# A change to a kernel

A Trainium2 kernel in raw Bass. Each change is traced through the code before it is run; then its result is given, and at the end why.

## The inputs

From the reference program:

~~~python
kernel_name = 'mk_xattn_seq_d2_seqx_r2_2a613f'
~~~

The reference program's inputs, by name, type and shape:

~~~text
x: float32 [2, 2048, 512]
ctx_1024: float32 [2, 77, 512]
mask_BxSxS2_ik0: int32 [2, 2048, 77]
L0_xattn_Wq: float32 [512, 512]
L0_xattn_bq: float32 [512]
L0_xattn_Wk: float32 [512, 512]
L0_xattn_bk: float32 [512]
L0_xattn_Wv: float32 [512, 512]
L0_xattn_bv: float32 [512]
L1_xattn_W_qkv: float32 [1536, 512]
L1_xattn_b_qkv: float32 [1536]
L1_xattn_W_o: float32 [512, 512]
L1_xattn_b_o: float32 [512]
L1_xattn_ln_gamma: float32 [512]
L1_xattn_ln_beta: float32 [512]
~~~

## The kernel

This version passes the check below. Parts that the changes do not touch are left out, as marked.

~~~python
from contextlib import ExitStack
import concourse.bass as bass
from concourse import mybir
F32 = mybir.dt.float32
F32R = mybir.dt.float32r
I32 = mybir.dt.int32
ALU = mybir.AluOpType
ACT = mybir.ActivationFunctionType
AX_X = mybir.AxisListType.X
BATCH, SEQ, DIM, KEYS = 2, 2048, 512, 77
HEADS = 16
HEAD_DIM = DIM // HEADS
P = 128
CH = DIM // P
GROUP_HEADS = P // HEAD_DIM
TILES = 4
BLOCK = TILES * P
BLOCKS = BATCH * SEQ // BLOCK
UNITS = BLOCKS * CH
GCOLS = GROUP_HEADS * KEYS
KC = 3
KROWS = -(-GCOLS // KC)
KSTART = [min(c * KROWS, GCOLS - KROWS) for c in range(KC)]
NEG = -1000000000.0
LN_EPS = 1e-05
SCALE = 1.0 / float(HEAD_DIM) ** 0.5
FIRST = 4
# ... lines 28 to 33 stand in the diff
        def sb(name, shape, dt=F32, stack=ctx):
            return stack.enter_context(nc.sbuf_tensor(name, shape, dt))
        def sem(name):
            return ctx.enter_context(nc.semaphore(name))
        with ExitStack() as prep:
            raw0 = sb("raw0", [P, CH, DIM], F32, prep)
            raw1 = sb("raw1", [P, CH, DIM], F32, prep)
            raw2 = sb("raw2", [P, CH, DIM], F32, prep)
            raw3 = sb("raw3", [P, CH, DIM], F32, prep)
            v1_h = sb("v1_h", [KEYS, BATCH, DIM], F32R, prep)
            v1_l = sb("v1_l", [KEYS, BATCH, DIM], F32R, prep)
            k0T = sb("k0T", [P, CH, BATCH * KEYS], F32, prep)
            v0T = sb("v0T", [P, CH, BATCH * KEYS], F32, prep)
# ... lines 47 to 59 stand in the diff
        wo_l = sb("wo_l", [P, CH, DIM], F32R)
        a0 = sb("a0", [P, CH, BATCH * KEYS])
        c0 = sb("c0", [P, BATCH * KEYS])
        u_h = sb("u_h", [KEYS, BATCH, DIM], F32R)
        u_l = sb("u_l", [KEYS, BATCH, DIM], F32R)
        v0_h = sb("v0_h", [KEYS, BATCH, DIM], F32R)
        v0_l = sb("v0_l", [KEYS, BATCH, DIM], F32R)
        kd_h = sb("kd_h", [P, BATCH, CH, GCOLS], F32R)
# ... lines 68 to 84 stand in the diff
        stat0 = sb("stat0", [P, 3, TILES])
        p0_h = sb("p0_h", [KEYS, 2, BLOCK], F32R)
        p0_l = sb("p0_l", [KEYS, 2, BLOCK], F32R)
        q_h = sb("q_h", [P, 2, BLOCK], F32R)
        q_l = sb("q_l", [P, 2, BLOCK], F32R)
        mx = sb("mx", [P, 2, TILES, GROUP_HEADS])
        sm = sb("sm", [P, 2, TILES, GROUP_HEADS])
        rc = sb("rc", [P, 2, TILES, GROUP_HEADS])
        bn6 = sb("bn6", [P, TILES, 6])
        both = sb("both", [P, TILES, 3])
        diff = sb("diff", [P, TILES])
        within = sb("within", [P, TILES])
        between = sb("between", [P, TILES])
        ve = sb("ve", [P, TILES])
        rs = sb("rs", [P, TILES])
        nb = sb("nb", [P, TILES])
        bank = [ctx.enter_context(nc.psum_tensor(f"bank{n}", [P, 512], F32)) for n in range(8)]
        ps_q, ps_s, ps_t, ps_pv, ps_out, ps_0 = bank[0], bank[1:3], bank[3:5], bank[5], bank[6], bank[7]
# ... lines 103 to 109 stand in the diff
        mm_v0, mm_u, mm_k1T, mm_v1T, mm_v1 = sem("mm_v0"), sem("mm_u"), sem("mm_k1T"), sem("mm_v1T"), sem("mm_v1")
        k0T_ready, v0T_ready, k1T_ready, v1T_ready = sem("k0T_ready"), sem("v0T_ready"), sem("k1T_ready"), sem("v1T_ready")
        wq_h_ready, wo_h_ready, u_h_ready, v1_h_ready = sem("wq_h_ready"), sem("wo_h_ready"), sem("u_h_ready"), sem("v1_h_ready")
        a0_ready, c0_ready, bq0_ready, u_ready, v0o_ready = sem("a0_ready"), sem("c0_ready"), sem("bq0_ready"), sem("u_ready"), sem("v0o_ready")
        v0_h_ready, v0_ready, kd_h_ready, kd_ready = sem("v0_h_ready"), sem("v0_ready"), sem("kd_h_ready"), sem("kd_ready")
        v1_ready, wq_ready, wo_ready = sem("v1_ready"), sem("wq_ready"), sem("wo_ready")
        ident_zero, ident_ready, kd_zero, vd_zero, const_ready = sem("ident_zero"), sem("ident_ready"), sem("kd_zero"), sem("vd_zero"), sem("const_ready")
        q_done, s_done, t_done, pv_done, out_done = sem("q_done"), sem("s_done"), sem("t_done"), sem("pv_done"), sem("out_done")
        l0_done, p0t_done = sem("l0_done"), sem("p0t_done")
        qh_ready, exp_done, pth_ready, cth_ready = sem("qh_ready"), sem("exp_done"), sem("pth_ready"), sem("cth_ready")
        xh_ready, exp0_done, p0h_ready, z_done = sem("xh_ready"), sem("exp0_done"), sem("p0h_ready"), sem("z_done")
        ql_ready, max_done, sub_done, sum_done, rcp_done = sem("ql_ready"), sem("max_done"), sem("sub_done"), sem("sum_done"), sem("rcp_done")
        ptl_ready, ctl_ready, y_done, bn_done, nb_done = sem("ptl_ready"), sem("ctl_ready"), sem("y_done"), sem("bn_done"), sem("nb_done")
        both_done, diff_done, within_done, between_done, var_done = sem("both_done"), sem("diff_done"), sem("within_done"), sem("between_done"), sem("var_done")
        neg0_done, kept0_done = sem("neg0_done"), sem("kept0_done")
        add0_done, sel0_done, max0_done, sub0_done = sem("add0_done"), sem("sel0_done"), sem("max0_done"), sem("sub0_done")
        sum0_done, rcp0_done, prob0_done, p0l_ready = sem("sum0_done"), sem("rcp0_done"), sem("prob0_done"), sem("p0l_ready")
        prob_done, xl_ready = sem("prob_done"), sem("xl_ready")
        rs_done, gamma_done, beta_done = sem("rs_done"), sem("gamma_done"), sem("beta_done")
        def units(i, k):
            return TURN * i + k
        def tiles(i, k, t):
            return TILES * TURN * i + TILES * k + t
        def chunks(i, k, c):
            return KC * TURN * i + KC * k + c
        def blocks(i, b):
            return 2 * i + b
        def wait(eng, semaphore, count):
            if not (type(count) is int and count <= 0):
                eng.wait_ge(semaphore, count)
        def unit_exists(i, k):
            return type(i) is not int or 0 <= k < UNITS
        def block_exists(i, b):
            return type(i) is not int or 0 <= b < BLOCKS
# ... lines 144 to 151 left out
        def part3(a_h, a_l, b_h, b_l):
            return ((a_h, b_h), (a_l, b_h), (a_h, b_l))
        def f32(ap):
            return ap.bitcast(F32)
        def wide(ap, n):
            return ap.unsqueeze(2).to_broadcast([ap.shape[0], ap.shape[1], n])
        block = ctx.enter_context(nc.Block())
        @block.sync
        def _(sp):
            sp.dma_start(ctxT_sb[:], ctxT.rearrange("(c p) k -> p c k", p=P)).then_inc(ld_ctx, 16)
# ... lines 162 to 175 stand in the diff
            for part, blocks_of in ((v1_h, vd_h), (v1_l, vd_l)):
                for c in range(KC):
                    done = KSTART[c] if c == 0 else KSTART[c - 1] + KROWS
                    while done < KSTART[c] + KROWS:
                        head, key = divmod(done, KEYS)
                        m = min(KEYS - key, KSTART[c] + KROWS - done)
                        r = done - KSTART[c]
                        own = slice(head * HEAD_DIM, (head + 1) * HEAD_DIM)
# ... lines 184 to 188 left out
            def next_inputs(i, b):
                if not block_exists(i, b + 1):
                    return
                j = i + (b + 1) // 2
                wait(sp, xl_ready, CH * blocks(i, b + 1))
# ... lines 194 to 219 stand in the diff
        def _(pool):
            def x_rest(i, b, c):
                if not block_exists(i, b):
                    return
                wait(pool, xh_ready, CH * blocks(i, b) + c + 1)
                nc.gpsimd.tensor_tensor(x_l[:, c], x_raw[:, c], f32(x_h[:, c]), ALU.subtract).then_inc(xl_ready, 1)
# ... lines 226 to 229 left out
            nc.gpsimd.memset(minus_half[:], -0.5).then_inc(const_ready, 1)
            for part in (kd_h, kd_l):
                nc.gpsimd.memset(f32(part[:]), 0.0).then_inc(kd_zero, 1)
            for c in range(CH):
                x_rest(0, 0, c)
            for part in (vd_h, vd_l):
# ... lines 236 to 253 stand in the diff
                m = TILES * blocks(i, b) + t
                wait(pool, z_done, m + 1)
                nc.gpsimd.tensor_tensor(y[:, t], y[:, t], rows_sb[:, 0], ALU.mult).then_inc(gamma_done, 1)
                wait(pool, gamma_done, m + 1)
                nc.gpsimd.tensor_tensor(y[:, t], y[:, t], rows_sb[:, 1], ALU.add).then_inc(beta_done, 1)
            def step(i, k):
# ... lines 260 to 280 stand in the diff
        @block.scalar
# ... lines 282 to 300 stand in the diff
                    return
                wait(act, sub0_done, blocks(i, b) + 1)
                wait(act, p0t_done, blocks(i, b))
                nc.scalar.activation(e0[:], m0[:], ACT.Exp).then_inc(exp0_done, 1)
            def round_p0(i, b):
                if not block_exists(i, b):
                    return
                wait(act, p0t_done, blocks(i, b) + 1)
                nc.scalar.activation(p0_h[:, b % 2], ps_0[0:KEYS, :], ACT.Copy).then_inc(p0h_ready, 1)
            def round_q(i, k):
                if not unit_exists(i, k):
                    return
                wait(act, q_done, units(i, k) + 1)
                nc.scalar.activation(q_h[:, k % 2], ps_q[:], ACT.Identity,
# ... lines 315 to 326 stand in the diff
            leave(bank[5:7], mm_k1T, k1T, 4, k1T_ready)
            leave(bank[3:5], mm_v1T, v1T, 5, v1T_ready)
            round_p0(0, 0)
            for b in range(BATCH):
                act.wait_ge(mm_v1, b + 1)
                nc.scalar.activation(v1_h[:, b], bank[5 + b][0:KEYS, :], ACT.Copy).then_inc(v1_h_ready, 1)
# ... lines 333 to 339 stand in the diff
                wait(act, sub_done, tiles(i, k, t) + 1)
                nc.scalar.activation(prob[:, k % 2, t], prob[:, k % 2, t], ACT.Exp, scale=SCALE).then_inc(exp_done, 1)
            def round_pt(i, k, c):
                if not unit_exists(i, k):
                    return
                if type(i) is int and k == 0 and c == 0:
                    act.wait_ge(vd_placed, 16 * 12)
                wait(act, t_done, chunks(i, k, c) + 1)
                nc.scalar.activation(pt_h[:, c], ps_t[c % 2][0:KROWS, :], ACT.Copy).then_inc(pth_ready, 1)
            def round_ct(i, k):
# ... lines 350 to 386 stand in the diff
            def layer0_scores(i, b):
                if not block_exists(i, b):
                    return
# ... lines 390 to 406 stand in the diff
                nc.vector.tensor_tensor(m0[:], m0[:], wide(stat0[:, 0], KEYS), ALU.subtract).then_inc(sub0_done, 1)
            def layer0_probs(i, b):
                if not block_exists(i, b):
                    return
                n = blocks(i, b)
                wait(dve, exp0_done, n + 1)
                nc.vector.reduce_sum(stat0[:, 1], e0[:], AX_X).then_inc(sum0_done, 1)
                wait(dve, sum0_done, n + 1)
                nc.vector.reciprocal(stat0[:, 2], stat0[:, 1]).then_inc(rcp0_done, 1)
                wait(dve, rcp0_done, n + 1)
                nc.vector.tensor_tensor(e0[:], e0[:], wide(stat0[:, 2], KEYS), ALU.mult).then_inc(prob0_done, 1)
# ... lines 418 to 431 left out
            for h in range(2):
                dve.wait_ge(mm_a0, h + 1)
                nc.vector.tensor_copy(a0[:, 2 * h:2 * h + 2].rearrange("p c k -> p (c k)"),
                                      bank[3 + h][:, 0:2 * BATCH * KEYS]).then_inc(a0_ready, 1)
            dve.wait_ge(mm_c0, 1)
            nc.vector.tensor_copy(c0[:], ps_0[:, 0:BATCH * KEYS]).then_inc(c0_ready, 1)
            dve.wait_ge(c0_ready, 1)
# ... lines 439 to 450 stand in the diff
            for b in range(BATCH):
                dve.wait_ge(v0o_ready, b + 1)
                nc.vector.tensor_copy(v0_h[:, b], v0o[:, b]).then_inc(v0_h_ready, 1)
            for b in range(BATCH):
                dve.wait_ge(v0_h_ready, b + 1)
                nc.vector.tensor_tensor(v0_l[:, b], v0o[:, b], f32(v0_h[:, b]), ALU.subtract).then_inc(v0_ready, 1)
# ... lines 457 to 462 left out
            for h in range(GROUP_HEADS):
                own, at = slice(h * HEAD_DIM, (h + 1) * HEAD_DIM), slice(h * KEYS, (h + 1) * KEYS)
                dve.wait_ge(kd_h_ready, h + 1)
                nc.vector.tensor_tensor(kd_l[own, :, :, at], k1T[own].rearrange("p c (b k) -> p b c k", b=BATCH),
                                        f32(kd_h[own, :, :, at]), ALU.subtract).then_inc(kd_ready, 1)
            p0_rest(0, 0)
            for b in range(BATCH):
# ... lines 470 to 492 stand in the diff
                wait(dve, pth_ready, chunks(i, k, c) + 1)
                nc.vector.tensor_tensor(pt_l[:, c], ps_t[c % 2][0:KROWS, :], f32(pt_h[:, c]),
                                        ALU.subtract).then_inc(ptl_ready, 1)
            def ct_rest(i, k):
# ... lines 497 to 564 stand in the diff
        def _(pe):
            def project(banks, weights, moving, made):
                for e in range(CH):
                    for c in range(CH):
                        mm = nc.tensor.matmul(banks[e // 2][:, (e % 2) * BATCH * KEYS:(e % 2 + 1) * BATCH * KEYS],
                                              weights[:, c, e * P:(e + 1) * P], moving[:, c],
                                              start=(c == 0), stop=(c == CH - 1))
                    if e % 2:
                        mm.then_inc(made, 1)
            def to_rows(banks, src, made):
                for b in range(BATCH):
                    for e in range(CH):
# ... lines 577 to 593 stand in the diff
                wait(pe, prob0_done, blocks(i, b) + 1)
                for t in range(TILES):
                    mm = nc.tensor.transpose(ps_0[0:KEYS, t * P:(t + 1) * P], e0[:, t], ident[:])
                mm.then_inc(p0t_done, 1)
            def query(i, k, first, last):
                if not unit_exists(i, k):
                    return
                b, g = k // CH, k % CH
                own = slice(g * P, (g + 1) * P)
# ... lines 603 to 617 stand in the diff
            def scores(i, k, t):
                if not unit_exists(i, k):
                    return
                b, g = k // CH, k % CH
                if t == 0:
                    wait(pe, ql_ready, units(i, k) + 1)
                wait(pe, sub_done, tiles(i, k, t) - 1)
                own = slice(t * P, (t + 1) * P)
                for m, (w, v) in enumerate(part3(q_h[:, k % 2, own], q_l[:, k % 2, own], kd_h[:, b % 2, g], kd_l[:, b % 2, g])):
                    mm = nc.tensor.matmul(ps_s[t % 2][:, 0:GCOLS], w, v, start=(m == 0), stop=(m == 2))
                mm.then_inc(s_done, 1)
            def transposes(i, k, c):
                if not unit_exists(i, k):
                    return
                if c == 0:
                    wait(pe, prob_done, tiles(i, k, TILES))
                wait(pe, ptl_ready, chunks(i, k, c) - (0, 2, 1)[c])
                for t in range(TILES):
                    mm = nc.tensor.transpose(ps_t[c % 2][0:KROWS, t * P:(t + 1) * P],
                                             prob[:, k % 2, t, KSTART[c]:KSTART[c] + KROWS], ident[:])
                mm.then_inc(t_done, 1)
# ... lines 639 to 649 left out
            def output(i, b, t):
                if not block_exists(i, b):
                    return
                own = slice(t * P, (t + 1) * P)
                wait(pe, y_done, TILES * blocks(i, b) + t)
                for m, (w, v) in enumerate(part3(p0_h[:, b % 2, own], p0_l[:, b % 2, own], v0_h[:, b % 2], v0_l[:, b % 2])):
                    nc.tensor.matmul(ps_out[:], w, v, start=(m == 0), stop=False)
# ... lines 657 to 663 stand in the diff
            pe.wait_ge(ld_w0k, 16)
            project(bank[1:3], raw0, ctxT_sb, mm_k0T)
            pe.wait_ge(ld_w0q, 16)
            pe.wait_ge(k0T_ready, CH)
            project(bank[3:5], raw1, k0T, mm_a0)
            pe.wait_ge(bq0_ready, 1)
            for c in range(CH):
# ... lines 671 to 687 stand in the diff
            project(bank[5:7], raw0, ctxT_sb, mm_k1T)
            transpose0(0, 0)
            pe.wait_ge(v0o_ready, BATCH)
            pe.wait_ge(ld_w1v, 16)
            project(bank[3:5], raw1, ctxT_sb, mm_v1T)
            pe.wait_ge(wq_ready, CH)
            pe.wait_ge(u_ready, BATCH)
            query(0, 0, 0, 3 * CH + 3)
            pe.wait_ge(k1T_ready, CH)
            pe.wait_ge(v1T_ready, CH)
            to_rows(bank[5:7], v1T, mm_v1)
            pe.wait_ge(kd_ready, GROUP_HEADS)
# ... lines 700 to 730 stand in the diff
def kernel(**inputs):
    import numpy as np
# ... lines 733 to 740 left out
    arrays = {
# ... lines 742 to 746 left out
        "w1q": w_qkv[:DIM].T, "w1k": w_qkv[DIM:2 * DIM].T, "w1v": w_qkv[2 * DIM:].T, "w1o": arr("L1_xattn_W_o").T,
        "cols": np.stack(by_channel).reshape(6, CH, P).transpose(2, 0, 1).reshape(P, 6 * CH),
        "rows": np.concatenate([arr("L1_xattn_ln_gamma"), arr("L1_xattn_ln_beta"), arr("L1_xattn_b_o")]),
    }
    arrays = {"in_" + n: np.ascontiguousarray(a) for n, a in arrays.items()}
# ... lines 752 to 758 stand in the diff
~~~

## The check

Each version is built for the chip and then run in the instruction-level simulator with its race detector on. The run must end, and the outputs must be finite and agree with the reference within bounds. A version can fail by a data race, a semaphore race, a deadlock, NaN or inf, wrong values, a read of memory that it has not written, or a refusal by the build. The simulator fills memory that was never written with NaN and refuses most reads of bytes that still belong to an earlier tile. The race detector takes semaphore waits and drains, with what follows from them, as order. Queue order serves between TensorE's matmuls and transposes, except in the row-tile case below; on another engine it does not order a compute instruction's write after an earlier compute instruction's read, whatever the distance. It also counts as data races, when nothing orders them, two engines on one PSUM bank and 32-partition quadrant, reads included; two matmuls from different row tiles of one tiling mode into one bank and quadrant; and two Pool instructions in which different Q7 cores both read or both write the same 16 partitions, the cores being counted from each operand's start partition. A wait on an engine's compute instruction covers its earlier compute instructions. Most reads of SBUF or PSUM bytes last written under another tensor's name are refused, padding included.

## Change 1, to the kernel above

~~~diff
--- before.py
+++ after.py
@@ -28,6 +28,7 @@
 TURN = 2 * CH
 TURNS = 3
 LOOP_END = FIRST + TURN * TURNS
+SP_TURNS = 2
 STEPS = UNITS + 4
 def xattn_kernel(nc, xT, x, mask, ctxT, w0k, w0q, w0v, w1q, w1k, w1v, w1o, cols, rows, out):
     with ExitStack() as ctx:
@@ -47,13 +48,15 @@
             k1T = sb("k1T", [P, CH, BATCH * KEYS], F32, prep)
             v1T = sb("v1T", [P, CH, BATCH * KEYS], F32, prep)
             v0o = sb("v0o", [KEYS, BATCH, DIM], F32, prep)
-        ct_h = sb("ct_h", [P, CH, BLOCK], F32R)
-        ct_l = sb("ct_l", [P, CH, BLOCK], F32R)
-        y = sb("y", [P, TILES, DIM])
-        x_nat = sb("x_nat", [P, TILES, DIM])
+            ctxT_sb = sb("ctxT_sb", [P, CH, BATCH * KEYS], F32, prep)
+            bq0_wide = sb("bq0_wide", [P, CH, P], F32, prep)
+            bo_sb = sb("bo_sb", [P, DIM], F32, prep)
+        ct_h = sb("ct_h", [P, 2, CH, BLOCK], F32R)
+        ct_l = sb("ct_l", [P, 2, CH, BLOCK], F32R)
         pt_h = sb("pt_h", [KROWS, KC, BLOCK], F32R)
         pt_l = sb("pt_l", [KROWS, KC, BLOCK], F32R)
         prob = sb("prob", [P, 2, TILES, GCOLS])
+        y = sb("y", [P, TILES, DIM])
         wq_h = sb("wq_h", [P, CH, DIM], F32R)
         wq_l = sb("wq_l", [P, CH, DIM], F32R)
         wo_h = sb("wo_h", [P, CH, DIM], F32R)
@@ -68,17 +71,14 @@
         kd_l = sb("kd_l", [P, BATCH, CH, GCOLS], F32R)
         vd_h = sb("vd_h", [KROWS, BATCH, CH, KC, P], F32R)
         vd_l = sb("vd_l", [KROWS, BATCH, CH, KC, P], F32R)
-        ctxT_sb = sb("ctxT_sb", [P, CH, BATCH * KEYS])
         cols_sb = sb("cols_sb", [P, 6, CH])
-        rows_sb = sb("rows_sb", [P, 3, DIM])
-        bq0_wide = sb("bq0_wide", [P, CH, P])
+        rows_sb = sb("rows_sb", [P, 2, DIM])
         ident = sb("ident", [P, P])
         minus_half = sb("minus_half", [P, TILES])
         x_raw = sb("x_raw", [P, CH, BLOCK])
         x_h = sb("x_h", [P, CH, BLOCK], F32R)
         x_l = sb("x_l", [P, CH, BLOCK], F32R)
         mask_sb = sb("mask_sb", [P, TILES, KEYS], I32)
-        s0 = sb("s0", [P, TILES, KEYS])
         n0 = sb("n0", [P, TILES, KEYS])
         m0 = sb("m0", [P, TILES, KEYS])
         e0 = sb("e0", [P, TILES, KEYS])
@@ -103,7 +103,8 @@
         ld_ctx, ld_cols, ld_rows = sem("ld_ctx"), sem("ld_cols"), sem("ld_rows")
         ld_w0k, ld_w0q, ld_w0v, ld_w1q = sem("ld_w0k"), sem("ld_w0q"), sem("ld_w0v"), sem("ld_w1q")
         ld_w1k, ld_w1v, ld_w1o = sem("ld_w1k"), sem("ld_w1v"), sem("ld_w1o")
-        ld_xT, ld_mask, ld_x = sem("ld_xT"), sem("ld_mask"), sem("ld_x")
+        ld_xT, ld_mask, ld_bo = sem("ld_xT"), sem("ld_mask"), sem("ld_bo")
+        ld_x = [sem(f"ld_x{t}") for t in range(TILES)]
         vd_placed = sem("vd_placed")
         stored = [sem(f"stored{t}") for t in range(TILES)]
         mm_k0T, mm_a0, mm_c0, mm_v0T = sem("mm_k0T"), sem("mm_a0"), sem("mm_c0"), sem("mm_v0T")
@@ -162,14 +163,14 @@
             sp.dma_start(raw0[:], w0k.rearrange("(c p) e -> p c e", p=P)).then_inc(ld_w0k, 16)
             sp.dma_start(raw1[:], w0q.rearrange("(c p) e -> p c e", p=P)).then_inc(ld_w0q, 16)
             sp.dma_start(x_raw[:].rearrange("p c t -> p (c t)"), xT[0, 0]).then_inc(ld_xT, 16)
-            sp.dma_start(raw2[:], w0v.rearrange("(c p) e -> p c e", p=P)).then_inc(ld_w0v, 16)
-            sp.dma_start(raw3[:], w1q.rearrange("(c p) e -> p c e", p=P)).then_inc(ld_w1q, 16)
+            sp.dma_start(raw3[:], w0v.rearrange("(c p) e -> p c e", p=P)).then_inc(ld_w0v, 16)
+            sp.dma_start(raw2[:], w1q.rearrange("(c p) e -> p c e", p=P)).then_inc(ld_w1q, 16)
             sp.wait_ge(mm_k0T, 2)
             sp.dma_start(raw0[:], w1k.rearrange("(c p) e -> p c e", p=P)).then_inc(ld_w1k, 16)
             sp.wait_ge(mm_a0, 2)
             sp.dma_start(raw1[:], w1v.rearrange("(c p) e -> p c e", p=P)).then_inc(ld_w1v, 16)
             sp.wait_ge(mm_v0T, 2)
-            sp.dma_start(raw2[:], w1o.rearrange("(c p) e -> p c e", p=P)).then_inc(ld_w1o, 16)
+            sp.dma_start(raw3[:], w1o.rearrange("(c p) e -> p c e", p=P)).then_inc(ld_w1o, 16)
             sp.wait_ge(vd_zero, 2)
             sp.wait_ge(v1_h_ready, BATCH)
             sp.wait_ge(v1_ready, BATCH)
@@ -194,26 +195,33 @@
                 wait(sp, sel0_done, blocks(i, b + 1))
                 sp.dma_start(x_raw[:].rearrange("p c t -> p (c t)"), xT[(b + 1) % 2, j]).then_inc(ld_xT, 16)
                 sp.dma_start(mask_sb[:].rearrange("p t k -> p (t k)"), mask[(b + 1) % 2, j]).then_inc(ld_mask, 16)
+            def load_rows(i, b, t):
+                if not block_exists(i, b):
+                    return
+                wait(sp, stored[t], 16 * blocks(i, b))
+                sp.dma_start(y[:, t, :], x[b % 2, TILES * (i + b // 2) + t]).then_inc(ld_x[t], 16)
             def store(i, b):
+                if not block_exists(i, b):
+                    return
                 for t in range(TILES):
                     wait(sp, beta_done, TILES * blocks(i, b) + t + 1)
                     sp.dma_start(out[b % 2, i + b // 2, t], y[:, t, :]).then_inc(stored[t], 16)
-            def rows_of_x(i, b):
-                if b > 0:
-                    wait(sp, y_done, TILES * blocks(i, b))
-                sp.dma_start(x_nat[:], x[b % 2, i + b // 2]).then_inc(ld_x, 16)
+                    if t > 0:
+                        load_rows(i, b + 1, t - 1)
+                load_rows(i, b + 1, TILES - 1)
             next_inputs(0, 0)
-            sp.wait_ge(mm_u, BATCH)
-            sp.wait_ge(wq_ready, CH)
-            rows_of_x(0, 0)
-            with sp.Fori(0, TURNS) as i:
-                for b in (1, 2):
+            sp.wait_ge(v0_ready, BATCH)
+            sp.wait_ge(mm_v1T, 2)
+            for t in range(TILES):
+                load_rows(0, 0, t)
+            next_inputs(0, 1)
+            with sp.Fori(0, SP_TURNS) as i:
+                for b in (2, 3):
                     next_inputs(i, b)
-                    store(i, b - 1)
-                    rows_of_x(i, b)
-            store(0, BLOCKS - 2)
-            rows_of_x(0, BLOCKS - 1)
-            store(0, BLOCKS - 1)
+                    store(i, b - 2)
+            for b in range(2 + 2 * SP_TURNS, BLOCKS + 2):
+                next_inputs(0, b)
+                store(0, b - 2)
             for t in range(TILES):
                 sp.wait_ge(stored[t], 16 * BLOCKS)
         @block.gpsimd
@@ -236,18 +244,19 @@
                 nc.gpsimd.memset(f32(part[:]), 0.0).then_inc(vd_zero, 1)
             for c in range(CH):
                 pool.wait_ge(wo_h_ready, c + 1)
-                nc.gpsimd.tensor_tensor(wo_l[:, c], raw2[:, c], f32(wo_h[:, c]), ALU.subtract).then_inc(wo_ready, 1)
+                nc.gpsimd.tensor_tensor(wo_l[:, c], raw3[:, c], f32(wo_h[:, c]), ALU.subtract).then_inc(wo_ready, 1)
             def scale_probs(i, k, t):
                 if not unit_exists(i, k):
                     return
                 wait(pool, rcp_done, tiles(i, k, t) + 1)
                 ap = prob[:, k % 2, t].rearrange("p (h k) -> p h k", k=KEYS)
                 nc.gpsimd.tensor_tensor(ap, ap, wide(rc[:, k % 2, t], KEYS), ALU.mult).then_inc(prob_done, 1)
-            def root(i, b):
-                if not block_exists(i, b):
-                    return
-                wait(pool, var_done, blocks(i, b) + 1)
-                nc.gpsimd.tensor_tensor(rs[:], ve[:], minus_half[:], ALU.pow).then_inc(rs_done, 1)
+            def root(i, b, h):
+                if not block_exists(i, b):
+                    return
+                own = slice(2 * h, 2 * h + 2)
+                wait(pool, var_done, 2 * blocks(i, b) + h + 1)
+                nc.gpsimd.tensor_tensor(rs[:, own], ve[:, own], minus_half[:, own], ALU.pow).then_inc(rs_done, 1)
             def affine(i, b, t):
                 if not block_exists(i, b):
                     return
@@ -260,21 +269,25 @@
                 g, b = k % CH, k // CH
                 scale_probs(i, k - 1, 3)
                 if g == 3:
+                    x_rest(i, b + 1, 1)
+                    x_rest(i, b + 1, 2)
+                if g == 0:
+                    affine(i, b - 2, 3)
+                scale_probs(i, k, 0)
+                if g == 3:
+                    x_rest(i, b + 1, 3)
+                    root(i, b - 1, 1)
+                scale_probs(i, k, 1)
+                if g == 2:
+                    root(i, b - 1, 0)
+                if g == 3:
+                    affine(i, b - 1, 0)
                     affine(i, b - 1, 1)
-                scale_probs(i, k, 0)
-                if g == 2:
-                    root(i, b - 1)
+                scale_probs(i, k, 2)
+                if g == 2:
+                    x_rest(i, b + 1, 0)
                 if g == 3:
                     affine(i, b - 1, 2)
-                scale_probs(i, k, 1)
-                if g == 2:
-                    for c in range(CH):
-                        x_rest(i, b + 1, c)
-                if g == 3:
-                    affine(i, b - 1, 3)
-                scale_probs(i, k, 2)
-                if g == 2:
-                    affine(i, b - 1, 0)
             pool.wait_ge(ld_rows, 16)
             pool.wait_ge(const_ready, 1)
             run(pool, step)
@@ -282,19 +295,21 @@
         def _(act):
             act.dma_start(cols_sb[:].rearrange("p a c -> p (a c)"), cols).then_inc(ld_cols, 16)
             act.dma_start(mask_sb[:].rearrange("p t k -> p (t k)"), mask[0, 0]).then_inc(ld_mask, 16)
+            flat = rows.rearrange("(o n) -> o n", o=1)
+            act.dma_start(bo_sb[:], flat[:, 2 * DIM:3 * DIM].to_broadcast([P, DIM])).then_inc(ld_bo, 16)
             act.dma_start(rows_sb[:].rearrange("p a d -> p (a d)"),
-                          rows.rearrange("(o n) -> o n", o=1).to_broadcast([P, 3 * DIM])).then_inc(ld_rows, 16)
+                          flat[:, 0:2 * DIM].to_broadcast([P, 2 * DIM])).then_inc(ld_rows, 16)
             def leave(banks, made, to, bias, ready):
                 for c in range(CH):
                     act.wait_ge(made, c // 2 + 1)
                     src = banks[c // 2][:, 0:2 * BATCH * KEYS].rearrange("p (e k) -> p e k", e=2)[:, c % 2]
                     nc.scalar.activation(to[:, c], src, ACT.Identity, bias=cols_sb[:, bias, c:c + 1]).then_inc(ready, 1)
-            def round_x(i, b):
+            def round_x(i, b, first, last):
                 if not block_exists(i, b):
                     return
                 wait(act, ld_xT, 16 * (blocks(i, b) + 1))
                 wait(act, q_done, CH * blocks(i, b))
-                for c in range(CH):
+                for c in range(first, last):
                     nc.scalar.activation(x_h[:, c], x_raw[:, c], ACT.Copy).then_inc(xh_ready, 1)
             def exp0(i, b):
                 if not block_exists(i, b):
@@ -315,12 +330,12 @@
                                      bias=cols_sb[:, 3, k % CH:k % CH + 1]).then_inc(qh_ready, 1)
             act.wait_ge(ld_cols, 16)
             leave(bank[1:3], mm_k0T, k0T, 1, k0T_ready)
-            round_x(0, 0)
+            round_x(0, 0, 0, CH)
             leave(bank[5:7], mm_v0T, v0T, 2, v0T_ready)
             exp0(0, 0)
             act.wait_ge(ld_w1q, 16)
             for c in range(CH):
-                nc.scalar.activation(wq_h[:, c], raw3[:, c], ACT.Copy).then_inc(wq_h_ready, 1)
+                nc.scalar.activation(wq_h[:, c], raw2[:, c], ACT.Copy).then_inc(wq_h_ready, 1)
             for b in range(BATCH):
                 act.wait_ge(mm_u, b + 1)
                 nc.scalar.activation(u_h[:, b], bank[1 + b][0:KEYS, :], ACT.Copy).then_inc(u_h_ready, 1)
@@ -333,7 +348,7 @@
             round_q(0, 0)
             act.wait_ge(ld_w1o, 16)
             for c in range(CH):
-                nc.scalar.activation(wo_h[:, c], raw2[:, c], ACT.Copy).then_inc(wo_h_ready, 1)
+                nc.scalar.activation(wo_h[:, c], raw3[:, c], ACT.Copy).then_inc(wo_h_ready, 1)
             def exps(i, k, t):
                 if not unit_exists(i, k):
                     return
@@ -350,37 +365,41 @@
                 if not unit_exists(i, k):
                     return
                 wait(act, pv_done, units(i, k) + 1)
-                nc.scalar.activation(ct_h[:, k % CH], ps_pv[:], ACT.Copy).then_inc(cth_ready, 1)
+                nc.scalar.activation(ct_h[:, k // CH % 2, k % CH], ps_pv[:], ACT.Copy).then_inc(cth_ready, 1)
             def normalise(i, b, t):
                 if not block_exists(i, b):
                     return
-                wait(act, nb_done, blocks(i, b) + 1)
+                wait(act, nb_done, 2 * blocks(i, b) + t // 2 + 1)
                 nc.scalar.activation(y[:, t], y[:, t], ACT.Identity, bias=nb[:, t:t + 1],
                                      scale=rs[:, t:t + 1]).then_inc(z_done, 1)
             def step(i, k):
                 g, b = k % CH, k // CH
                 exps(i, k, 0)
+                round_pt(i, k - 2, 2)
+                if g == 3:
+                    normalise(i, b - 1, 0)
+                exps(i, k, 1)
                 round_ct(i, k - 2)
                 if g == 3:
                     normalise(i, b - 1, 1)
-                exps(i, k, 1)
+                exps(i, k, 2)
                 round_pt(i, k - 1, 0)
+                if g == 1:
+                    exp0(i, b + 1)
                 if g == 3:
                     normalise(i, b - 1, 2)
-                if g == 2:
-                    exp0(i, b + 1)
                 round_q(i, k + 1)
-                exps(i, k, 2)
+                if g == 2:
+                    round_x(i, b + 1, 0, 1)
+                exps(i, k, 3)
+                if g == 2:
+                    round_x(i, b + 1, 1, 2)
                 round_pt(i, k - 1, 1)
+                if g == 2:
+                    round_x(i, b + 1, 2, CH)
+                    round_p0(i, b + 1)
                 if g == 3:
                     normalise(i, b - 1, 3)
-                if g == 2:
-                    round_x(i, b + 1)
-                exps(i, k, 3)
-                round_pt(i, k - 1, 2)
-                if g == 2:
-                    round_p0(i, b + 1)
-                    normalise(i, b - 1, 0)
             run(act, step)
         @block.vector
         def _(dve):
@@ -390,17 +409,16 @@
                 n = blocks(i, b)
                 v = slice(b % 2 * KEYS, (b % 2 + 1) * KEYS)
                 wait(dve, l0_done, n + 1)
-                nc.vector.tensor_tensor(s0[:], ps_0[:, 0:TILES * KEYS].rearrange("p (t k) -> p t k", k=KEYS),
+                nc.vector.tensor_tensor(m0[:], ps_0[:, 0:TILES * KEYS].rearrange("p (t k) -> p t k", k=KEYS),
                                         c0[:, v].unsqueeze(1).to_broadcast([P, TILES, KEYS]), ALU.add).then_inc(add0_done, 1)
                 wait(dve, ld_mask, 16 * (n + 1))
                 nc.vector.tensor_scalar(n0[:], mask_sb[:], 0.0, NEG, ALU.is_equal, ALU.mult).then_inc(neg0_done, 1)
                 wait(dve, add0_done, n + 1)
                 wait(dve, neg0_done, n + 1)
-                nc.vector.scalar_tensor_tensor(out=s0[:], in0=n0[:], scalar=0.0, in1=s0[:],
+                nc.vector.scalar_tensor_tensor(out=m0[:], in0=n0[:], scalar=0.0, in1=m0[:],
                                                op0=ALU.is_equal, op1=ALU.mult).then_inc(kept0_done, 1)
                 wait(dve, kept0_done, n + 1)
-                wait(dve, exp0_done, n)
-                nc.vector.tensor_tensor(m0[:], s0[:], n0[:], ALU.add).then_inc(sel0_done, 1)
+                nc.vector.tensor_tensor(m0[:], m0[:], n0[:], ALU.add).then_inc(sel0_done, 1)
                 wait(dve, sel0_done, n + 1)
                 nc.vector.reduce_max(stat0[:, 0], m0[:], AX_X).then_inc(max0_done, 1)
                 wait(dve, max0_done, n + 1)
@@ -439,12 +457,12 @@
             layer0_scores(0, 0)
             for c in range(CH):
                 dve.wait_ge(wq_h_ready, c + 1)
-                nc.vector.tensor_tensor(wq_l[:, c], raw3[:, c], f32(wq_h[:, c]), ALU.subtract).then_inc(wq_ready, 1)
+                nc.vector.tensor_tensor(wq_l[:, c], raw2[:, c], f32(wq_h[:, c]), ALU.subtract).then_inc(wq_ready, 1)
             layer0_probs(0, 0)
-            dve.wait_ge(ld_rows, 16)
+            dve.wait_ge(ld_bo, 16)
             for b in range(BATCH):
                 dve.wait_ge(mm_v0, b + 1)
-                nc.vector.tensor_tensor(v0o[:, b], bank[3 + b][0:KEYS, :], rows_sb[0:KEYS, 2], ALU.add).then_inc(v0o_ready, 1)
+                nc.vector.tensor_tensor(v0o[:, b], bank[3 + b][0:KEYS, :], bo_sb[0:KEYS], ALU.add).then_inc(v0o_ready, 1)
             for b in range(BATCH):
                 dve.wait_ge(u_h_ready, b + 1)
                 nc.vector.tensor_tensor(u_l[:, b], bank[1 + b][0:KEYS, :], f32(u_h[:, b]), ALU.subtract).then_inc(u_ready, 1)
@@ -470,23 +488,25 @@
                 dve.wait_ge(v1_h_ready, b + 1)
                 nc.vector.tensor_tensor(v1_l[:, b], bank[5 + b][0:KEYS, :], f32(v1_h[:, b]), ALU.subtract).then_inc(v1_ready, 1)
             q_rest(0, 0)
-            def scores_minus_max(i, k, t):
-                if not unit_exists(i, k):
-                    return
-                wait(dve, s_done, tiles(i, k, t) + 1)
+            def softmax_part(i, k, t):
+                here = unit_exists(i, k)
+                pk, pt = (k, t - 1) if t > 0 else (k - 1, TILES - 1)
+                before = unit_exists(i, pk)
                 scores = ps_s[t % 2][:, 0:GCOLS].rearrange("p (h k) -> p h k", k=KEYS)
-                nc.vector.reduce_max(mx[:, k % 2, t], scores, AX_X).then_inc(max_done, 1)
-                wait(dve, max_done, tiles(i, k, t) + 1)
-                nc.vector.tensor_tensor(prob[:, k % 2, t].rearrange("p (h k) -> p h k", k=KEYS), scores,
-                                        wide(mx[:, k % 2, t], KEYS), ALU.subtract).then_inc(sub_done, 1)
-            def sums(i, k, t):
-                if not unit_exists(i, k):
-                    return
-                wait(dve, exp_done, tiles(i, k, t) + 1)
-                nc.vector.reduce_sum(sm[:, k % 2, t], prob[:, k % 2, t].rearrange("p (h k) -> p h k", k=KEYS),
-                                     AX_X).then_inc(sum_done, 1)
-                wait(dve, sum_done, tiles(i, k, t) + 1)
-                nc.vector.reciprocal(rc[:, k % 2, t], sm[:, k % 2, t]).then_inc(rcp_done, 1)
+                if here:
+                    wait(dve, s_done, tiles(i, k, t) + 1)
+                    nc.vector.reduce_max(mx[:, k % 2, t], scores, AX_X).then_inc(max_done, 1)
+                if before:
+                    wait(dve, exp_done, tiles(i, pk, pt) + 1)
+                    nc.vector.reduce_sum(sm[:, pk % 2, pt], prob[:, pk % 2, pt].rearrange("p (h k) -> p h k", k=KEYS),
+                                         AX_X).then_inc(sum_done, 1)
+                if here:
+                    wait(dve, max_done, tiles(i, k, t) + 1)
+                    nc.vector.tensor_tensor(prob[:, k % 2, t].rearrange("p (h k) -> p h k", k=KEYS), scores,
+                                            wide(mx[:, k % 2, t], KEYS), ALU.subtract).then_inc(sub_done, 1)
+                if before:
+                    wait(dve, sum_done, tiles(i, pk, pt) + 1)
+                    nc.vector.reciprocal(rc[:, pk % 2, pt], sm[:, pk % 2, pt]).then_inc(rcp_done, 1)
             def pt_rest(i, k, c):
                 if not unit_exists(i, k):
                     return
@@ -497,68 +517,69 @@
                 if not unit_exists(i, k):
                     return
                 wait(dve, cth_ready, units(i, k) + 1)
-                nc.vector.tensor_tensor(ct_l[:, k % CH], ps_pv[:], f32(ct_h[:, k % CH]), ALU.subtract).then_inc(ctl_ready, 1)
+                nc.vector.tensor_tensor(ct_l[:, k // CH % 2, k % CH], ps_pv[:], f32(ct_h[:, k // CH % 2, k % CH]),
+                                        ALU.subtract).then_inc(ctl_ready, 1)
             def residual(i, b, t):
                 if not block_exists(i, b):
                     return
                 m = TILES * blocks(i, b) + t
                 wait(dve, out_done, m + 1)
-                if t == 0:
-                    wait(dve, ld_x, 16 * (blocks(i, b) + 1))
-                wait(dve, stored[t], 16 * blocks(i, b))
-                nc.vector.tensor_tensor(y[:, t], ps_out[:], x_nat[:, t], ALU.add).then_inc(y_done, 1)
+                wait(dve, ld_x[t], 16 * (blocks(i, b) + 1))
+                nc.vector.tensor_tensor(y[:, t], ps_out[:], y[:, t], ALU.add).then_inc(y_done, 1)
                 wait(dve, y_done, m + 1)
                 nc.vector.bn_stats(bn6[:, t], y[:, t]).then_inc(bn_done, 1)
-            def variance(i, b):
-                if not block_exists(i, b):
-                    return
-                n = blocks(i, b)
-                wait(dve, bn_done, TILES * (n + 1))
-                nc.vector.tensor_tensor(both[:], bn6[:, :, 0:3], bn6[:, :, 3:6], ALU.add).then_inc(both_done, 1)
-                nc.vector.tensor_tensor(diff[:], bn6[:, :, 1], bn6[:, :, 4], ALU.subtract).then_inc(diff_done, 1)
+            def variance(i, b, h):
+                if not block_exists(i, b):
+                    return
+                n, own = 2 * blocks(i, b) + h, slice(2 * h, 2 * h + 2)
+                wait(dve, bn_done, 2 * (n + 1))
+                nc.vector.tensor_tensor(both[:, own], bn6[:, own, 0:3], bn6[:, own, 3:6], ALU.add).then_inc(both_done, 1)
+                nc.vector.tensor_tensor(diff[:, own], bn6[:, own, 1], bn6[:, own, 4], ALU.subtract).then_inc(diff_done, 1)
                 wait(dve, both_done, n + 1)
-                nc.vector.tensor_scalar(within[:], both[:, :, 2], 1.0 / DIM, LN_EPS, ALU.mult, ALU.add).then_inc(within_done, 1)
+                nc.vector.tensor_scalar(within[:, own], both[:, own, 2], 1.0 / DIM, LN_EPS,
+                                        ALU.mult, ALU.add).then_inc(within_done, 1)
                 wait(dve, diff_done, n + 1)
-                nc.vector.scalar_tensor_tensor(out=between[:], in0=diff[:], scalar=0.25, in1=diff[:],
+                nc.vector.scalar_tensor_tensor(out=between[:, own], in0=diff[:, own], scalar=0.25, in1=diff[:, own],
                                                op0=ALU.mult, op1=ALU.mult).then_inc(between_done, 1)
                 wait(dve, within_done, n + 1)
                 wait(dve, between_done, n + 1)
-                nc.vector.tensor_tensor(ve[:], within[:], between[:], ALU.add).then_inc(var_done, 1)
-            def offset(i, b):
-                if not block_exists(i, b):
-                    return
-                wait(dve, rs_done, blocks(i, b) + 1)
-                nc.vector.scalar_tensor_tensor(out=nb[:], in0=both[:, :, 1], scalar=-0.5, in1=rs[:],
+                nc.vector.tensor_tensor(ve[:, own], within[:, own], between[:, own], ALU.add).then_inc(var_done, 1)
+            def offset(i, b, h):
+                if not block_exists(i, b):
+                    return
+                own = slice(2 * h, 2 * h + 2)
+                wait(dve, rs_done, 2 * blocks(i, b) + h + 1)
+                nc.vector.scalar_tensor_tensor(out=nb[:, own], in0=both[:, own, 1], scalar=-0.5, in1=rs[:, own],
                                                op0=ALU.mult, op1=ALU.mult).then_inc(nb_done, 1)
             def step(i, k):
                 g, b = k % CH, k // CH
-                scores_minus_max(i, k, 0)
-                sums(i, k - 1, 3)
+                softmax_part(i, k, 0)
+                pt_rest(i, k - 2, 2)
+                if g == 2:
+                    residual(i, b - 1, 1)
+                    variance(i, b - 1, 0)
+                if g == 3:
+                    variance(i, b - 1, 1)
+                softmax_part(i, k, 1)
+                ct_rest(i, k - 2)
+                if g == 1:
+                    layer0_scores(i, b + 1)
                 if g == 2:
                     residual(i, b - 1, 2)
-                ct_rest(i, k - 2)
-                scores_minus_max(i, k, 1)
-                sums(i, k, 0)
+                softmax_part(i, k, 2)
                 pt_rest(i, k - 1, 0)
                 if g == 2:
-                    residual(i, b - 1, 3)
-                    variance(i, b - 1)
-                    layer0_scores(i, b + 1)
-                scores_minus_max(i, k, 2)
+                    offset(i, b - 1, 0)
+                if g == 3:
+                    offset(i, b - 1, 1)
                 q_rest(i, k + 1)
-                sums(i, k, 1)
+                softmax_part(i, k, 3)
                 pt_rest(i, k - 1, 1)
                 if g == 1:
+                    layer0_probs(i, b + 1)
                     residual(i, b - 1, 0)
                 if g == 2:
-                    offset(i, b - 1)
-                    layer0_probs(i, b + 1)
-                scores_minus_max(i, k, 3)
-                sums(i, k, 2)
-                pt_rest(i, k - 1, 2)
-                if g == 1:
-                    residual(i, b - 1, 1)
-                if g == 2:
+                    residual(i, b - 1, 3)
                     p0_rest(i, b + 1)
             run(dve, step)
         @block.tensor
@@ -577,17 +598,18 @@
                         mm = nc.tensor.transpose(banks[b][0:KEYS, e * P:(e + 1) * P],
                                                  src[:, e, b * KEYS:(b + 1) * KEYS], ident[:])
                     mm.then_inc(made, 1)
-            def layer0(i, b):
-                if not block_exists(i, b):
-                    return
-                wait(pe, ld_xT, 16 * (blocks(i, b) + 1))
-                wait(pe, p0l_ready, blocks(i, b))
-                for t in range(TILES):
-                    for c in range(CH):
-                        mm = nc.tensor.matmul(ps_0[:, t * KEYS:(t + 1) * KEYS], x_raw[:, c, t * P:(t + 1) * P],
-                                              a0[:, c, b % 2 * KEYS:(b % 2 + 1) * KEYS],
-                                              start=(c == 0), stop=(c == CH - 1))
-                mm.then_inc(l0_done, 1)
+            def layer0(i, b, t):
+                if not block_exists(i, b):
+                    return
+                if t == 0:
+                    wait(pe, ld_xT, 16 * (blocks(i, b) + 1))
+                    wait(pe, p0l_ready, blocks(i, b))
+                for c in range(CH):
+                    mm = nc.tensor.matmul(ps_0[:, t * KEYS:(t + 1) * KEYS], x_raw[:, c, t * P:(t + 1) * P],
+                                          a0[:, c, b % 2 * KEYS:(b % 2 + 1) * KEYS],
+                                          start=(c == 0), stop=(c == CH - 1))
+                if t == TILES - 1:
+                    mm.then_inc(l0_done, 1)
             def transpose0(i, b):
                 if not block_exists(i, b):
                     return
@@ -603,15 +625,20 @@
                 if first == 0:
                     wait(pe, ql_ready, units(i, k))
                 for m in range(first, last):
-                    c, part = divmod(m, 3)
-                    if c < CH:
-                        if g == 0 and part == 0:
+                    if m < 2 * CH:
+                        c = m // 2
+                        if g == 0 and m % 2 == 0:
+                            wait(pe, xh_ready, CH * blocks(i, b) + c + 1)
+                        w, v = (wq_h, wq_l)[m % 2][:, c, own], x_h[:, c]
+                    elif m < 2 * CH + 3:
+                        if g == 0 and m == 2 * CH:
+                            wait(pe, p0l_ready, blocks(i, b) + 1)
+                        w, v = part3(u_h[:, b % 2, own], u_l[:, b % 2, own], p0_h[:, b % 2], p0_l[:, b % 2])[m - 2 * CH]
+                    else:
+                        c = m - 2 * CH - 3
+                        if g == 0:
                             wait(pe, xl_ready, CH * blocks(i, b) + c + 1)
-                        w, v = part3(wq_h[:, c, own], wq_l[:, c, own], x_h[:, c], x_l[:, c])[part]
-                    else:
-                        if g == 0 and part == 0:
-                            wait(pe, p0l_ready, blocks(i, b) + 1)
-                        w, v = part3(u_h[:, b % 2, own], u_l[:, b % 2, own], p0_h[:, b % 2], p0_l[:, b % 2])[part]
+                        w, v = wq_h[:, c, own], x_l[:, c]
                     mm = nc.tensor.matmul(ps_q[:], w, v, start=(m == 0), stop=(m == 3 * CH + 2))
                 if last == 3 * CH + 3:
                     mm.then_inc(q_done, 1)
@@ -657,7 +684,7 @@
                 if t == 0:
                     wait(pe, ctl_ready, CH * (blocks(i, b) + 1))
                 for c in range(CH):
-                    for m, (w, v) in enumerate(part3(ct_h[:, c, own], ct_l[:, c, own], wo_h[:, c], wo_l[:, c])):
+                    for m, (w, v) in enumerate(part3(ct_h[:, b % 2, c, own], ct_l[:, b % 2, c, own], wo_h[:, c], wo_l[:, c])):
                         mm = nc.tensor.matmul(ps_out[:], w, v, start=False, stop=(c == CH - 1 and m == 2))
                 mm.then_inc(out_done, 1)
             pe.wait_ge(ld_ctx, 16)
@@ -671,17 +698,18 @@
                 mm = nc.tensor.matmul(ps_0[:, 0:BATCH * KEYS], bq0_wide[:, c], k0T[:, c], start=(c == 0), stop=(c == CH - 1))
             mm.then_inc(mm_c0, 1)
             pe.wait_ge(ld_w0v, 16)
-            project(bank[5:7], raw2, ctxT_sb, mm_v0T)
+            project(bank[5:7], raw3, ctxT_sb, mm_v0T)
             pe.wait_ge(a0_ready, 2)
             pe.wait_ge(c0_ready, 1)
-            layer0(0, 0)
+            for t in range(TILES):
+                layer0(0, 0, t)
             pe.wait_ge(v0T_ready, CH)
             pe.wait_ge(ident_ready, 1)
             to_rows(bank[3:5], v0T, mm_v0)
             pe.wait_ge(ld_w1q, 16)
             for b in range(BATCH):
                 for c in range(CH):
-                    mm = nc.tensor.matmul(bank[1 + b][0:KEYS, :], v0T[:, c, b * KEYS:(b + 1) * KEYS], raw3[:, c],
+                    mm = nc.tensor.matmul(bank[1 + b][0:KEYS, :], v0T[:, c, b * KEYS:(b + 1) * KEYS], raw2[:, c],
                                           start=(c == 0), stop=(c == CH - 1))
                 mm.then_inc(mm_u, 1)
             pe.wait_ge(ld_w1k, 16)
@@ -700,31 +728,37 @@
             def step(i, k):
                 g, b = k % CH, k // CH
                 scores(i, k, 0)
-                query(i, k + 1, 0, 8)
-                if g == 2:
-                    output(i, b - 1, 3)
-                if type(i) is int and k == 2:
-                    pe.wait_ge(vd_placed, 16 * 12)
+                query(i, k + 1, 0, 5)
+                if g == 2:
+                    output(i, b - 1, 2)
+                if g == 0:
+                    layer0(i, b + 1, 0)
+                context(i, k - 2, 1)
+                scores(i, k, 1)
                 context(i, k - 2, 2)
-                if g == 2:
-                    layer0(i, b + 1)
-                scores(i, k, 1)
+                query(i, k + 1, 5, 10)
                 transposes(i, k - 1, 0)
-                query(i, k + 1, 8, 15)
+                if g == 0:
+                    layer0(i, b + 1, 1)
+                scores(i, k, 2)
+                query(i, k + 1, 10, 15)
+                transposes(i, k - 1, 1)
                 if g == 1:
                     output(i, b - 1, 0)
-                scores(i, k, 2)
-                transposes(i, k - 1, 1)
+                if g == 2:
+                    output(i, b - 1, 3)
+                if g == 0:
+                    layer0(i, b + 1, 2)
+                scores(i, k, 3)
+                if g == 1:
+                    output(i, b - 1, 1)
+                if g == 0:
+                    layer0(i, b + 1, 3)
+                transposes(i, k - 1, 2)
                 if type(i) is int and k == 1:
+                    pe.wait_ge(vd_placed, 16 * 12)
                     pe.wait_ge(v0_ready, BATCH)
                 context(i, k - 1, 0)
-                if g == 1:
-                    output(i, b - 1, 1)
-                scores(i, k, 3)
-                transposes(i, k - 1, 2)
-                context(i, k - 1, 1)
-                if g == 1:
-                    output(i, b - 1, 2)
                 if g == 2:
                     transpose0(i, b + 1)
             run(pe, step)
@@ -752,7 +786,7 @@
     nc = bacc.Bacc("TRN2", target_bir_lowering=False, num_devices=1)
     aps = {n[3:]: nc.dram_tensor(n, a.shape, mybir.dt.from_np(a.dtype), kind="ExternalInput").ap() for n, a in arrays.items()}
     out = nc.dram_tensor("out_0", (BATCH, SEQ, DIM), F32, kind="ExternalOutput").ap()
-    aps["x"] = aps["x"].rearrange("b (j t p) d -> b j p t d", t=TILES, p=P)
+    aps["x"] = aps["x"].rearrange("b (n p) d -> b n p d", p=P)
     xattn_kernel(nc, **aps, out=out.rearrange("b (j t p) d -> b j t p d", t=TILES, p=P))
     r = run_bass_kernel_spmd(nc, [arrays], core_ids=[0])
     return r.results[0]["out_0"]
~~~

### Trace

1. The hunks in order:
- `SP_TURNS = 2` is added. `STEPS = UNITS + 4` stays.
- Prep gains `ctxT_sb`, `bq0_wide` and `bo_sb`. `ct_h`/`ct_l` get two slots, `y` moves after `prob`, and `x_nat` and `s0` go.
- `rows_sb` shrinks to two rows. `ld_x` becomes four semaphores, and `ld_bo` is added.
- SP: raw2 and raw3 swap. `load_rows` fills `y` directly. Stores run two blocks behind the inputs.
- Pool: `root` is halved. `x_rest` is spread over g 2 and 3. Affine tile 3 moves to `g == 0` with `b - 2`.
- ACT: `bo_sb` DMA, split `round_x`, reordered step. DVE: m0 in place, `softmax_part`, halved variance and offset. PE: layer0 per tile, reordered query and context.
- Host: `x` is viewed per 128-row tile.

2. Space. The prep stack reaches 61472 bytes. The tensors laid over it are ct_h 16384, ct_l 16384, pt_h 6144, pt_l 6144, prob 9856 and y 8192, together 63104. The rest:
- wq/wo 32768 gives 95872; a0 and c0 3080 gives 98952; u/v0 16384 gives 115336.
- kd 19712 gives 135048; vd 24576 gives 159624; cols 96, rows 4096, ident 512 and minus_half 16 give 164344.
- x 24576 gives 188920; mask 1232, n0/m0/e0 3696 and stat0 48 give 193896.
- p0 and q 16384 gives 210280; the small ones 624 gives 210904.

About 208 KiB, 212992 bytes, is usable according to the Trainium skill's SBUF page. Padding of the small tensors adds a few hundred bytes at most, so it fits.

3. Does the first write of `y` (bytes 54912 to 63104) cross live prep data? Below it lie `ctxT_sb`, `bq0_wide` and `bo_sb`. SP waits `v0_ready` 2, after DVE's `v0o` used `bo_sb`, and `mm_v1T` 2, PE's last use of `ctxT_sb`, which also covers the earlier `bq0_wide` matmuls. Closed by those two waits.

4. ct slots: ct_h[0] is on raw0, ct_h[1] on raw1, ct_l[0] on raw2, ct_l[1] on raw3. The last raw3 readers are ACT's `wo_h` and Pool's `wo_l`. DVE first writes ct_l[1] for unit 4 in step 6. It waits `cth_ready`, which follows `pv_done`, and PE had waited `prob_done`, a Pool increment after `wo_l`. Closed.

5. m0: the wait on `exp0_done` before its rewrite is gone. DVE's `layer0_probs` of the previous block already waited `exp0_done, n + 1`, so ACT's read is over. The in-place steps wait on `add0_done` and `kept0_done`. Closed.

6. SP trips. Before the loop blocks 1 and 2 are loaded. At i = 0, b = 2 it loads block 3 and stores 0, and b = 3 loads 4 and stores 1. At i = 1 it loads 5 and 6 and stores 2 and 3. The tail b = 6..9 loads 7 and stores 4 to 7. The load of y block n waits `stored[t]` at 16n, after the store of that tile. Indices and counts agree.

7. PE, ACT and DVE order in step k. `context(k-2, 2)` follows `scores(k, 1)`, and its `pt_rest(k-2, 2)` follows `softmax_part(k, 0)`, which of step k's score tiles needs only tile 0. `output(b-1, 2)` at g = 2 needs residual 1, placed before `softmax_part(k, 1)`. `output(b-1, 3)` needs residual 2, before part 2. pt_h rewrites wait `t_done` of transposes issued after the earlier context. No cycle appears in the printed lines; lines 639 to 649 are left out.

8. Halved statistics. `variance(b, h)` waits `bn_done` at 4n + 2h + 2. Root and offset match at 2n + h + 1. ACT's normalise waits `2n + t // 2 + 1`. Old `nb` and `rs` readers are covered because Pool's affine waited `z_done` before the next root. The counts hold, given affine runs only for real blocks.

9. Does affine run only for real blocks? The new line is:
`if g == 0: affine(i, b - 2, 3)`.
Its guard is `type(i) is not int or 0 <= b < BLOCKS`, which returns True for any b when `i` is a loop register. FIRST is 4 and `LOOP_END = FIRST + TURN * TURNS` = 28, so the loop covers k = 4..11 per turn. The body of `run` is among the omitted lines; these constants and the register test fix that shape. At k = 4, g = 0 and b = 1, so the call is `affine(i, -1, 3)`. For i = 0 that is block -1, and the guard does not drop it. Every other block argument in the loop is at least b - 1 = 0, and every unit argument at least k - 2 = 2, so this is the only stray call.

10. What the stray call does. m = 4 * (2i - 1) + 3 = -1 at i = 0. `wait(pool, z_done, m + 1)` is an expression in i, so it is emitted with value 0 and passes. Pool multiplies `y[:, 3]` by gamma. `wait(pool, gamma_done, 0)` also passes, and the beta add reads and writes the same bytes. No effective wait stands between these two instructions.

11. Who else touches `y[:, 3]` then? SP's `load_rows(0, 0, 3)` writes it and increments `ld_x[3]`, which only DVE's `residual` waits on, for tile 3 first in step 6. Pool at step 4 has waited `rcp_done`, `xh_ready` and the like. None follows from `ld_x[3]`, so DMA write and Pool read-modify-write are unordered on every schedule. If the load came later still, Pool would read unwritten or foreign bytes. The load is issued once `v0_ready` and `mm_v1T` are met, in the prologue, so it has most likely landed by step 4.

12. Does a missing last call hang the run? Block 7 tile 3 would need k = 36, while `STEPS` is 36 and block 7's other work ends at k = 35. If `run` stops at k = 35, the tile 3 calls are k = 4, 8, ..., 24 in the loop (blocks -1 to 4), then 28 and 32 (blocks 5 and 6), eight in all. The stray one replaces the missing one, `beta_done` still reaches 32, and SP does not hang.

13. Further effects. `gamma_done` is one ahead from step 4 on, so in `affine(0, 0)` the wait for 1 is already met and the beta add is not ordered behind the gamma multiply. `beta_done` is one ahead as well: SP's wait for 1 passes before block 0 tile 0 is finished, and that store races normalise and affine. Results would also be wrong: block 0 tile 3 takes its residual from x * gamma + beta, and the last tile 3 would miss its affine.

14. Ranking. The races share one cause, a `b - 2` block index in the first loop turn that the guard cannot reject. Met first are Pool's in-place accesses to `y[:, 3]` at step 4, unordered with the row load and with each other, followed by the store of tile 0 that is let through early. Wrong values come behind these, and a read of unwritten bytes needs an unlikely late load. The forecast is a data race.

Verdict before the run: it fails with a data race (chance of passing: 3 in 100).

### Result

The version failed with a data race.

~~~text
RaceCondition: Single-core race (core 0)
READ(y) without proper synchronization with prior op WRITE(y) that updates ld_x3 to 16, but this READ only waited on ld_x3 >= 0. The prior op is SDMA packets on HWDGE queue of SP (qSPDynamicHW) engines 0,1,2,3,4,5,6,7,8,9,10,11,12,13,14,15 (#26 on engine 0).
Prior Instruction I-88 :  SP DMACopy out=[dt.float32@y_set+1536:[[2048, 128], [1, 512]]] in=[dt.float32@in_x_set+196608:[[512, 128], [1, 512]]] queue=qSPDynamicHW mode=Copy oob_is_err=True cce_op=AluOpType.bypass single_packet=False ant_dge_precooked=True  update:S[ld_x3]+=16
Current Instruction I-442 :  PL TensorTensor wait:S[z_done]>=R[Pool_tmp_439] out=[dt.float32@y_set+1536:[[2048, 128], [1, 512]]] in=[dt.float32@y_set+1536:[[2048, 128], [1, 512]], dt.float32@rows_sb_set:[[1024, 128], [1, 512]]] op=AluOpType.mult  update:S[gamma_done]++1
~~~

## Trying a fix

Steps 9 to 11 of the trace found this. I-442 is the stray `affine(i, b - 2, 3)`, a Pool read of `y` at +1536; I-88 is the row load that sets `ld_x3` to 16, of which Pool has waited only for 0.

~~~diff
--- before.py
+++ after.py
@@ -272,6 +272,4 @@
                     x_rest(i, b + 1, 1)
                     x_rest(i, b + 1, 2)
-                if g == 0:
-                    affine(i, b - 2, 3)
                 scale_probs(i, k, 0)
                 if g == 3:
@@ -289,4 +287,5 @@
                 if g == 3:
                     affine(i, b - 1, 2)
+                    affine(i, b - 1, 3)
             pool.wait_ge(ld_rows, 16)
             pool.wait_ge(const_ready, 1)
~~~

Tile 3 now runs at the end of step g 3 with `b - 1`, first at k = 7 and last at k = 35, so no block is stray or missing and `beta_done` ends at 32. The new risk is a deadlock: Pool waits there for ACT's last `normalise`. ACT needs scores tile 3 and the query, whose `x_rest` calls, like `root`, precede the wait. No cycle appears; a fault hidden behind the first, or in left-out lines, remains possible. Chance of passing: 83 in 100.

The patched version passed the check.

The run confirms that the patched version passes; it was not run on a chip. The patch cures the fault: every block gets its tile 3 affine, and none is stray. It gives up the change's placement of that call at `g == 0`: Pool now waits for ACT's last `normalise` of a `g == 3` step before it reaches `scale_probs(i, k - 1, 3)` of the next. No other printed block index needs mending.

## Why change 1 failed

The rule comes from the simulator's message and from the Trainium skill's DMA page: the data of a DMA is ordered by its completion semaphore. Before the change, tile 3's affine stood under `g == 3` with `b - 1`, which is never negative in the loop, and its wait on `z_done` was a real one. A chip would be harmed too (not run): by the code, block 0's tile 3 gets a stray affine, block 7's tile 3 gets none, and `gamma_done` and `beta_done` run one ahead.

The trace in hindsight. Steps 9 to 11 decided it, and they hold. Step 1's "two blocks behind the inputs" holds only for the call arguments: as step 6 lists, the block loaded is three ahead of the block stored. Recounted: 61472, 63104 and 210904 bytes; eight tile 3 calls at k = 4 to 32; `beta_done` reaching 32. Step 9 inferred the shape of `run` from constants, and the register wait in the message agrees with it; step 7 rested partly on left-out lines. Step 13's early store and counters one ahead were not run; the patched version has no stray call and so lacks them. Its pass settles in the simulator the doubts on the reused prep memory and the orders of PE, DVE and ACT, as those lines are unchanged; on Pool it vouches for an order in which tile 3's affine has moved.

To carry over. When a software-pipelined stage is moved to a later step with a larger block lag, evaluate its index at the loop's first register-driven trip and check that the existence guard acts there, and that the last block's call still falls inside the step count.
